# A change to a kernel

A Trainium2 kernel in raw Bass. Each change is traced through the code before it is run; then its result is given, and at the end why.

## The inputs

From the reference program:

~~~python
kernel_name = 'mk_seq_postln_d1_jaxref_r4_233e1b'
_drawn_inputs = setup_inputs
def setup_inputs(seed: int=0):
    np.random.seed(seed)
    _w = jnp.asarray
    def _L0_attn_setup():
        import jax, jax.numpy as jnp
        import numpy as np
        D_MODEL = 512
        HEADS = 16
        HEAD_DIM = D_MODEL // HEADS
        key = jax.random.key(seed)
        k1, k2, k3 = jax.random.split(key, 3)
        B, S = (1, 512)
        x = jax.random.normal(k1, (B, S, D_MODEL), dtype=jnp.float32)
        Wqkv_w = jax.random.normal(k2, (D_MODEL + 2 * HEAD_DIM, D_MODEL), dtype=jnp.float32) * D_MODEL ** (-0.5)
        Wqkv_b = jnp.zeros((D_MODEL + 2 * HEAD_DIM,), dtype=jnp.float32)
        out_w = jax.random.normal(k3, (D_MODEL, D_MODEL), dtype=jnp.float32) * D_MODEL ** (-0.5)
        out_b = jnp.zeros((D_MODEL,), dtype=jnp.float32)
        return {'x': x, 'Wqkv_w': Wqkv_w, 'Wqkv_b': Wqkv_b, 'out_w': out_w, 'out_b': out_b}
    _L0_attn_in = _L0_attn_setup()
    def _L0_ffn_setup():
        import jax, jax.numpy as jnp
        import numpy as np
        B, S, D, E, FF, TOPK = (4, 512, 512, 8, 128, 2)
        key = jax.random.key(seed)
        k0, k1, k2, k3, k4 = jax.random.split(key, 5)
        x = jax.random.normal(k0, (B, S, D), dtype=jnp.float32)
        router_w = jax.random.normal(k1, (E, D), dtype=jnp.float32) * 0.02
        w1 = jax.random.normal(k2, (E, D, FF), dtype=jnp.float32) * 0.02
        w2 = jax.random.normal(k3, (E, FF, D), dtype=jnp.float32) * 0.02
        w3 = jax.random.normal(k4, (E, D, FF), dtype=jnp.float32) * 0.02
        return {'x': x, 'router_w': router_w, 'w1': w1, 'w2': w2, 'w3': w3}
    _L0_ffn_in = _L0_ffn_setup()
    _d = {'L0_attn_x': _L0_attn_in['x'], 'L0_attn_Wqkv_w': _L0_attn_in['Wqkv_w'], 'L0_attn_Wqkv_b': _L0_attn_in['Wqkv_b'], 'L0_attn_out_w': _L0_attn_in['out_w'], 'L0_attn_out_b': _L0_attn_in['out_b'], 'L0_ffn_router_w': _L0_ffn_in['router_w'], 'L0_ffn_w1': _L0_ffn_in['w1'], 'L0_ffn_w2': _L0_ffn_in['w2'], 'L0_ffn_w3': _L0_ffn_in['w3']}
    _x0 = _d['L0_attn_x']
    _d['L0_attn_x'] = jax.random.normal(jax.random.fold_in(jax.random.key(seed), 1), (2, 2048, 512), dtype=_x0.dtype)
    del _x0
    return _d
def setup_inputs(seed=0):
    import zlib
    import numpy as np
    out = dict(_drawn_inputs(seed))
    spreads = {'L0_attn_Wqkv_b': (0.0, 0.1), 'L0_attn_out_b': (0.0, 0.1)}
    factors = {'L0_ffn_router_w': 3.723, 'L0_ffn_w1': 3.29, 'L0_ffn_w2': 3.215, 'L0_ffn_w3': 3.214}
    for name, (base, spread) in spreads.items():
        noise = np.random.default_rng([zlib.crc32(name.encode()), seed]).standard_normal(out[name].shape)
        drawn = base * np.exp(spread * noise) if base else spread * noise
        out[name] = jnp.asarray(drawn.astype(out[name].dtype))
    for name, factor in factors.items():
        out[name] = (out[name] * factor).astype(out[name].dtype)
    return out
~~~

## The kernel

This version passes the check below. Parts that the changes do not touch are left out, as marked.

~~~python
from contextlib import ExitStack, nullcontext
import concourse.bass as bass
from concourse import mybir
F32, F32R, BF16, U32 = mybir.dt.float32, mybir.dt.float32r, mybir.dt.bfloat16, mybir.dt.uint32
ACT, ALU, AX = mybir.ActivationFunctionType, mybir.AluOpType, mybir.AxisListType.X
P = 128
B, S, D = 2, 2048, 512
H, HD = 16, 32
E, FF = 8, 128
EPS = 1e-5
SCALE = HD ** -0.5
BT = 512
NG = S // BT
DC = D // P
TB = BT // P
NQ = S // P
HC = P // HD
HJ = H // HC
W = H * P
HW = W // 2
PAIR = 2 * P
NP = 6
LAG = 2
HIGH_LAG, LOW_LAG = 4, 5
WARM = 24
BOUND = 60.0
BOUND_KV = 1e9
EARLY, LATE = range(5), range(5, E)
TILES = [(q, k) for q in range(NQ) for k in [q] + list(range(q))]
FIRST = [TILES.index((q, q)) for q in range(NQ)]
LAST = [FIRST[q] + q for q in range(NQ)]
NT = len(TILES)
BY_PE = [0] + [1] * 9 + [2] * (NQ - 10)
ADDED = [t for q in range(NQ) for t in range(FIRST[q] + 1, LAST[q] + 1 - BY_PE[q])]
ADDS = len(ADDED)
PV_ORDER = [t for q in range(NQ) for t in
            ([FIRST[q] + 1, FIRST[q]] + list(range(FIRST[q] + 2, LAST[q] + 1)) if q % TB
             else range(FIRST[q], LAST[q] + 1))]
def den_lag(q):
    return 4 if q >= TB else 3
def split_at(q, lag):
    t = LAST[q] + den_lag(q) + lag
    return t if t <= LAST[q // TB * TB + TB - 1] else None
def normalised_at(g, t):
    return [q for q in range(TB * g, TB * g + TB - 1)
            if LAST[q] + (3 if g and q == TB * g else 4) == t]
def denominators_at(t):
    return [q for q in range(NQ) if LAST[q] + den_lag(q) == t]
def ring_of(g):
    uses = []
    for t in range(FIRST[TB * g], LAST[TB * g + TB - 1] + 1):
        uses += [("scores", 2 * t), ("scores", 2 * t + 1)]
        uses += [("den", q) for q in denominators_at(t) if q >= TB * g]
    return uses
RING = [ring_of(g) for g in range(NG)]
RING_AT = [{use: n for n, use in enumerate(RING[g])} for g in range(NG)]
def adds_until(t):
    return sum(a <= t for a in ADDED)
def left_to_pe(t):
    q = TILES[t][0]
    return t > LAST[q] - BY_PE[q] or FIRST[q] + 1 not in ADDED
CHUNKS = [[(c, min(BT, (q + 1) * P - c)) for c in range(0, (q + 1) * P, BT)] for q in range(NQ)]
BLOCK_MAXIMA = [sum(H * len(CHUNKS[q]) for q in range(TB * g, TB * (g + 1))) for g in range(NG)]
def build(nc, xT, x, wqkvT, bq, bvk, owT, ob, rT, w1, w2, w3, out):
    ctx = ExitStack()
    with ctx:
        def sb(name, shape, dt=F32):
            return ctx.enter_context(nc.sbuf_tensor(name, shape, dt))
        def sem(name):
            return ctx.enter_context(nc.semaphore(name))
# ... lines 71 to 89 left out
        q_hi = sb("q_hi", [P, 2, HJ, PAIR], F32R)
# ... lines 91 to 139 left out
        xT_raw = [res[i][:, :, :].rearrange("p t d -> p (t d)").rearrange("p (c t) -> p c t", c=DC) for i in range(2)]
        stack_rows = q_st[0][:, :, :].rearrange("p h n -> p (h n)").rearrange("p (n c t) -> p n c t", n=2, c=DC)
        xT_hi, xT_lo = stack_rows[:, 0], stack_rows[:, 1]
# ... lines 143 to 147 left out
        def half_of(t):
            return slice((t % 2) * P, (t % 2 + 1) * P)
        sc = ctx.enter_context(nc.psum_tensor("sc", [P, 3, 2, 512], F32))
        LOW = [sc[:, i // 2, i % 2, :] for i in range(6)]
        top = [ctx.enter_context(nc.psum_tensor(f"bank{i}", [P, 512], F32)) for i in (6, 7)]
# ... lines 153 to 172 left out
        projected = sem("projected")
        high_out = sem("high_out")
# ... lines 175 to 191 left out
        xT_high = sem("xT_high")
        xT_low = sem("xT_low")
        biased = sem("biased")
        outproj = sem("outproj")
        resid1 = sem("resid1")
# ... lines 197 to 203 left out
        part_done = sem("part_done")
        rpart_ready = sem("rpart_ready")
# ... lines 206 to 231 left out
        waited_apart = sem("waited_apart")
        GAIN = {
            xT_in: 16 * NG, res_in[0]: 16 * NG // 2, res_in[1]: 16 * NG // 2,
            **{stack_in[i][c]: 64 * NG for i in range(2) for c in range(HC)},
            stored[0]: 16 * TB * NG // 2, stored[1]: 16 * TB * NG // 2,
            projected: 5 * NG, high_out: 5 * NG, low_out: 5 * NG, kv_half: NG, kv_ready: NG, vT_turned: NG, v_ready: NG,
            scored: 2 * NT, exped: 2 * NT, masked: 2 * NQ, pv_done: NT, add_v: ADDS,
            summed: NQ, rden_ready: NQ, rden_few_ready: NQ, rden_turned: NQ,
            ctx_out: NQ, ctx_high: NQ, ctx_low: NQ,
            xT_high: NG, xT_low: NG, part_done: NG, rpart_ready: NG,
            prod_done: E * NG,
            biased: 16 * NG, outproj: TB * NG, resid1: TB * NG, mv_ready: 2 * NG, eps_in: 2 * NG,
            rstd_ready: 2 * NG, x1_ready: TB * NG, x1_turned: TB * NG, x1T_ready: TB * NG,
            x1Tb_ready: TB * NG, routed: NG, dtop_ready: NG, etop_ready: NG, ghl_ready: NG,
            gates_turned: NG, gT_ready: NG, up_done: E * NG, gate_done: E * NG,
            silu_done: E * NG, h_done: E * NG, down_done: TB * NG, resid2: TB * NG,
            out_ready: TB * NG, v_step: V_STEPS, guard_step: 4 * NG, squared: NG, normed: NG, norms_ready: NG, norms_turned: NG,
            top_ready: NG, verdict_ready: NG, max_scored: sum(BLOCK_MAXIMA),
            max_read: sum(BLOCK_MAXIMA), max_step: sum(map(max_steps, range(NG))), max_ready: NG,
        }
        def count(b, s, n):
            assert n > 0, (s, n)
            return b * GAIN[s] + n
        def if_more(eng, b, g):
            return eng.If(b < B - 1) if g + 1 == NG else nullcontext()
        def gate_bank(e):
            return top[(e + 1) % 2]
        def gates_bank():
            return top[0][0:3 * E, 0:BT // 2].bitcast(BF16)
        def q_bank(g, j):
            return LOW[j - 2] if g == 0 and j >= 2 else top[j % 2][:, :]
        def score_half(g, u):
            return sc[:, RING_AT[g]["scores", u] % 3, :, :]
        def den_bank(q):
            g = q // TB
            return sc[:, RING_AT[g]["den", q] % 3, 0, :] if q % TB < TB - 1 else top[0][:, :]
        def squares_bank(g):
            return LOW[5] if g == 0 else top[1]
        def spread_bank(c):
            return (LOW[2], LOW[3], LOW[4], top[0][:, :])[c]
        def spread_heads(c, n):
            return q_st[0][:, c * HJ + 2 * n:c * HJ + 2 * n + 2, :]
        def down_bank(g, t):
            return LOW[4 + t] if t < 2 else top[t - 2][:, :]
        block = ctx.enter_context(nc.Block())
        @block.sync
        def _(sp):
            for c in range(DC):
                sp.dma_start(xT_raw[0][:, c, :], xT[0, c * P:(c + 1) * P, 0:BT]).then_inc(first_in[c], 16)
            def load_x(seq, g):
                sp.dma_start(res[g % 2][:, :, :], x[seq, (g % NG) * BT:(g % NG + 1) * BT, :]
                             .rearrange("(t p) d -> p t d", p=P)).then_inc(res_in[g % 2], 16)
            def stack_queries(b, g, halves=range(2)):
                sp.wait_ge(low_out, count(b, low_out, 5 * (g + 1)))
                for half in halves:
                    for c in range(HC):
                        for part in range(4):
                            src = (q_hi, q_hi, q_lo, q_lo)[part]
                            sp.dma_start(
                                q_st[half][part * HD:(part + 1) * HD, c * HJ:(c + 1) * HJ, :].bitcast(F32),
                                src[c * HD:(c + 1) * HD, half, :, :].bitcast(F32),
                            ).then_inc(stack_in[half][c], 16)
            stack_queries(0, 0, halves=[1])
            load_x(0, 0)
            with sp.Fori(0, B) as b:
                def sequence_of(g):
                    return b if g < NG else nc.s_assert_within(
                        b + 1, 1, B - 1, skip_runtime_bounds_check_because="if_more is around it")
                def load_xT(g):
                    sp.dma_start(xT_raw[g % 2], xT[sequence_of(g), :, (g % NG) * BT:(g % NG + 1) * BT]
                                 .rearrange("(c p) t -> p c t", p=P)).then_inc(xT_in, 16)
                def store(g):
                    for t in range(TB):
                        sp.wait_ge(out_ready, count(b, out_ready, TB * g + t + 1))
                        sp.sem_inc(waited_apart, 1)
                        row = g * BT + t * P
                        sp.dma_start(out[b, row:row + P, :], res[g % 2][:, t, :]).then_inc(stored[g % 2], 16)
                for g in range(NG):
                    if g:
                        store(g - 1)
                    with if_more(sp, b, g):
                        if g:
                            sp.wait_ge(stored[(g + 1) % 2], count(b, stored[(g + 1) % 2], 16 * TB * ((g + 1) // 2)))
                            sp.sem_inc(waited_apart, 1)
                        load_xT(g + 1)
                        sp.wait_ge(xT_low, count(b, xT_low, g + 1))
                        sp.sem_inc(waited_apart, 1)
                        load_x(sequence_of(g + 1), g + 1)
                        stack_queries(b, g + 1)
                store(NG - 1)
                sp.wait_ge(stored[(NG - 1) % 2], count(b, stored[(NG - 1) % 2], GAIN[stored[(NG - 1) % 2]]))
                sp.sem_inc(waited_apart, 1)
            sp.wait_ge(stored[0], B * GAIN[stored[0]])
            sp.wait_ge(stored[1], B * GAIN[stored[1]])
        @block.gpsimd
        def _(pool):
            steps = [0]
            def step(ins):
                steps[0] += 1
                ins.then_inc(const_step, 1)
                pool.wait_ge(const_step, steps[0])
            nc.gpsimd.memset(rT_sb[:, :, :], 0.0).then_inc(rT_cleared, 1)
            step(nc.gpsimd.memset(ident[:, :], 0.0))
            step(nc.gpsimd.affine_select(out=ident[:, :], in_=ident[:, :], compare_op=ALU.not_equal, fill=1.0,
# ... lines 336 to 375 left out
            with pool.Fori(0, B) as b:
                def mask(q):
                    t = FIRST[q]
                    for half in range(2):
                        pool.wait_ge(exped, count(b, exped, 2 * t + half + 1))
                        pool.sem_inc(waited_apart, 1)
                        tile = prob[t % NP][:, half * HW:(half + 1) * HW].rearrange("p (h q) -> p h q", h=H // 2)
                        nc.gpsimd.affine_select(out=tile, in_=tile, compare_op=ALU.is_ge, fill=0.0, base=0,
                                                pattern=[[0, H // 2], [1, P]], channel_multiplier=-1).then_inc(masked, 1)
                def load_experts(part):
                    with pool.If(b < B - 1):
                        if part < 2:
                            dst, src = ((w1_sb, w1), (w3_sb, w3))[part]
                            for c in range(DC):
                                pool.dma_start(dst[:, :, c, :], src[:, c * P:(c + 1) * P, :]
                                               .rearrange("e p f -> p e f")).then_inc(experts_in, 16)
                        else:
                            pool.dma_start(w2_sb[:, :, :], w2.rearrange("e f d -> f e d")).then_inc(experts_in, 16)
                def add_bias(g):
                    pool.wait_ge(res_in[g % 2], count(b, res_in[g % 2], 16 * (g // 2 + 1)))
                    pool.sem_inc(waited_apart, 1)
                    pool.dma_start(res[g % 2][:, :, :],
                                   ob_sb[:, :].rearrange("p (t d) -> p t d", t=1).broadcast_to([P, TB, D]),
                                   accum_op=ALU.add).then_inc(biased, 16)
                def make_rstd(n):
                    pool.wait_ge(mv_ready, count(b, mv_ready, n))
                    pool.sem_inc(waited_apart, 1)
                    nc.gpsimd.tensor_scalar(rstd[:, :], mv[:, :, 1], EPS, None, ALU.add).then_inc(eps_in, 1)
                    pool.wait_ge(eps_in, count(b, eps_in, n))
                    nc.gpsimd.tensor_tensor(out=rstd[:, :], in0=rstd[:, :], in1=mhalf[:, :],
                                            op=ALU.pow).then_inc(rstd_ready, 1)
                for g in range(NG):
# ... lines 408 to 410 left out
                            make_rstd(2 * g)
                        if q == TB * g + 1:
                            add_bias(g)
                        if q == 2:
                            load_experts(0)
                        if q == 3:
                            load_experts(1)
                            load_experts(2)
                    with if_more(pool, b, g):
                        pool.wait_ge(xT_high, count(b, xT_high, g + 1))
                        nc.gpsimd.tensor_tensor(out=xT_lo, in0=xT_raw[(g + 1) % 2],
                                                in1=xT_hi.bitcast(F32), op=ALU.subtract).then_inc(xT_low, 1)
                    make_rstd(2 * g + 1)
                make_rstd(2 * NG)
        @block.scalar
        def _(act):
            for c in range(DC):
                act.dma_start(wq_raw[c], wqkvT[c * P:(c + 1) * P, :]).then_inc(first_in[c], 16)
            act.dma_start(bq_sb[:, :], bq).then_inc(biases_in, 16)
            act.dma_start(bvk_sb[:, :], bvk).then_inc(biases_in, 16)
            act.wait_ge(rT_cleared, 1)
            nc.scalar.activation(warm[:, :], rT_sb[:, 0, E:E + 2], ACT.Copy)
            for c in range(DC):
                act.wait_ge(first_in[c], 2 * 16)
                nc.scalar.activation(wq_hi[:, c, 0:D + 2 * HD], wq_raw[c], ACT.Copy).then_inc(first_high, 1)
                nc.scalar.activation(start_hi[:, c, :], xT_raw[0][:, c, :], ACT.Copy).then_inc(first_high, 1)
            act.dma_start(rT_sb[:, :, 0:E], rT.rearrange("(c p) e -> p c e", p=P)).then_inc(weights_in, 16)
            act.dma_start(ob_sb[:, :], ob.rearrange("(a n) -> a n", a=1).broadcast_to([P, D])).then_inc(weights_in, 16)
            act.dma_start(ow_raw, owT.rearrange("(c p) e -> p c e", p=P)).then_inc(weights_in, 16)
            act.wait_ge(const_step, 6 + 5)
            nc.scalar.activation(pick[:, :], pick_f, ACT.Copy).then_inc(pick_ready, 1)
            nc.scalar.activation(spread_sel[:, :], spread_f, ACT.Copy).then_inc(spread_ready, 1)
            act.wait_ge(biases_in, 2 * 16)
            def split_high_k(b, g):
                act.wait_ge(projected, count(b, projected, 5 * g + 1))
                nc.scalar.activation(kv_sum, LOW[4][0:2 * HD, :], ACT.Identity, bias=bvk_sb[:, :]).then_inc(kv_half, 1)
                act.wait_ge(kv_ready, count(b, kv_ready, g + 1))
                cols = slice((g % NG) * BT, (g % NG + 1) * BT)
                for part in (0, 2):
                    last = nc.scalar.activation(k_st[part * HD:(part + 1) * HD, cols], kT_sb, ACT.Copy)
                last.then_inc(high_out, 1)
            def square_kv(b, g):
                if g:
                    act.wait_ge(normed, count(b, normed, g))
                act.wait_ge(kv_ready, count(b, kv_ready, g + 1))
                nc.scalar.activation(squares_kv, kv_sum, ACT.Square)
            def split_high_q(b, g, j):
                act.wait_ge(projected, count(b, projected, 5 * g + 2 + j))
                nc.scalar.activation(q_hi[:, :, j, :], q_bank(g, j).rearrange("p (n t) -> p n t", n=2), ACT.Identity,
                                     bias=bq_sb[:, j:j + 1]).then_inc(high_out, 1)
            def square_q(b, g, j):
                act.wait_ge(high_out, count(b, high_out, 5 * g + 2 + j))
                ins = nc.scalar.activation(squares[:, j, :].rearrange("p (n t) -> p n t", n=2),
                                           q_hi[:, :, j, :].bitcast(F32), ACT.Square)
                if j == HJ - 1:
                    ins.then_inc(squared, 1)
            split_high_k(0, 0)
# ... lines 468 to 470 left out
            act.wait_ge(consts_ready, 1)
            nc.scalar.activation(gT[:, :], rden[:, :], ACT.Copy).then_inc(pick_ready, 1)
            for j in range(1, HJ):
                split_high_q(0, 0, j)
                square_q(0, 0, j)
                if j < HJ - 1:
                    part = slice((j - 1) * DC // 2, j * DC // 2)
                    act.wait_ge(weights_in, 3 * 16)
                    nc.scalar.activation(ow_hi[:, part, :], ow_raw[:, part, :], ACT.Copy).then_inc(ow_high, 1)
            for n, c in ((0, 0), (0, 1), (1, 0), (1, 1), (1, 2), (1, 3)):
                act.wait_ge(spread, HC * n + c + 1)
                nc.scalar.activation(spread_heads(c, n), spread_bank(c).rearrange("p (j t) -> p j t", j=2),
                                     ACT.Copy).then_inc(kept_by_act, 1)
            act.wait_ge(pick_ready, 2)
            with act.Fori(0, B) as b:
                def exp_tile(t):
                    q, _ = TILES[t]
                    if t >= NP:
# ... lines 489 to 492 left out
                        else:
                            act.wait_ge(add_v, count(b, add_v, adds_until(max(old, FIRST[TILES[old][0]] + 1))))
                    if q and q % TB == 0 and t == FIRST[q]:
                        act.wait_ge(h_done, count(b, h_done, E * (q // TB)))
# ... lines 497 to 500 left out
                                             scale=SCALE).then_inc(exped, 1)
                def split_high_context(g, t):
                    if t % 2 == 0:
                        for c in range(HC):
                            arrived = stack_in[t // 2][c]
                            act.wait_ge(arrived, count(b, arrived, 64 * (g + 1)))
                    act.wait_ge(ctx_out, count(b, ctx_out, TB * g + t + 1))
                    toks = slice(t * P, (t + 1) * P)
                    nc.scalar.activation(ctx_hi[:, t // 2, :, half_of(t)], ctxn[:, :, toks], ACT.Copy).then_inc(ctx_high, 1)
                def split_high_x(g):
                    act.wait_ge(xT_in, count(b, xT_in, 16 * g))
                    nc.scalar.activation(xT_hi, xT_raw[g % 2], ACT.Copy).then_inc(xT_high, 1)
                def keep_x1Tb(g):
                    for t in range(TB):
                        act.wait_ge(x1T_ready, count(b, x1T_ready, TB * g + t + 1))
                        nc.scalar.activation(x1Tb[:, :, t * P:(t + 1) * P], x1T[:, :, t * P:(t + 1) * P],
                                             ACT.Copy).then_inc(x1Tb_ready, 1)
                def finish(g):
                    for e in range(E):
                        act.wait_ge(up_done, count(b, up_done, E * g + e + 1))
                        if e >= 4:
                            act.wait_ge(prod_done, count(b, prod_done, E * g + e - 3))
                        nc.scalar.activation(silu[e % 4], LOW[2 * (e % 3)], ACT.Silu).then_inc(silu_done, 1)
                        if e == 0:
                            act.wait_ge(dtop_ready, count(b, dtop_ready, g + 1))
                            nc.scalar.activation(etop[:, :], dtop[:, :], ACT.Tanh, scale=0.5).then_inc(etop_ready, 1)
                        if e == 2:
                            act.wait_ge(gates_turned, count(b, gates_turned, g + 1))
                            nc.scalar.activation(gT[0:3 * E, :], gates_bank(), ACT.Copy).then_inc(gT_ready, 1)
                for g in range(NG):
                    t1 = LAST[TB * g + TB - 1]
                    for t in range(FIRST[TB * g], t1 + 1):
                        exp_tile(t)
                        for n in range(TB - 1):
                            if split_at(TB * g + n, HIGH_LAG) == t:
                                split_high_context(g, n)
                    for n in range(TB - 1):
                        if split_at(TB * g + n, HIGH_LAG) is None:
                            split_high_context(g, n)
                    with if_more(act, b, g):
                        split_high_x(g + 1)
                    split_high_context(g, TB - 1)
                    nc.scalar.activation(warm[:, 1:2], warm[:, 0:1], ACT.Silu)
                    with if_more(act, b, g):
                        split_high_k(b, g + 1)
                        square_kv(b, g + 1)
                        for j in range(3):
                            split_high_q(b, g + 1, j)
                            square_q(b, g + 1, j)
                    keep_x1Tb(g)
# ... lines 551 to 556 left out
        def _(dve):
            for c in range(DC):
# ... lines 559 to 561 left out
                nc.vector.tensor_tensor(wq_lo[:, c, :], wq_raw[c][:, 0:D], wq_hi[:, c, 0:D].bitcast(F32),
                                        ALU.subtract).then_inc(first_low, 1)
                dve.wait_ge(first_high, 2 * c + 2)
                nc.vector.tensor_tensor(start_lo[:, c, :], xT_raw[0][:, c, :], start_hi[:, c, :].bitcast(F32),
                                        ALU.subtract).then_inc(first_low, 1)
            dve.wait_ge(consts_ready, 1)
            dve.wait_ge(biases_in, 2 * 16)
            def add_kv(b, g):
                dve.wait_ge(kv_half, count(b, kv_half, g + 1))
                dve.sem_inc(waited_apart, 1)
                nc.vector.tensor_tensor(kv_sum, LOW[4][2 * HD:4 * HD, :], kv_sum, ALU.add).then_inc(kv_ready, 1)
            def split_low_k(b, g):
                cols = slice((g % NG) * BT, (g % NG + 1) * BT)
                dve.wait_ge(high_out, count(b, high_out, 5 * g + 1))
                for part in (1, 3):
                    last = nc.vector.tensor_tensor(k_st[part * HD:(part + 1) * HD, cols], kT_sb,
                                                   k_st[0:HD, cols].bitcast(F32), ALU.subtract)
                last.then_inc(low_out, 1)
            def split_low_q(b, g, j):
                dve.wait_ge(high_out, count(b, high_out, 5 * g + 2 + j))
                nc.vector.scalar_tensor_tensor(
                    out=q_lo[:, :, j, :], in0=q_bank(g, j).rearrange("p (n t) -> p n t", n=2),
                    scalar=bq_sb[:, j:j + 1], in1=q_hi[:, :, j, :].bitcast(F32), op0=ALU.add, op1=ALU.subtract).then_inc(low_out, 1)
            def keep_v(b, g):
                dve.wait_ge(vT_turned, count(b, vT_turned, g + 1))
                nc.vector.tensor_copy(v_sb[:, TB * (g % NG):TB * (g % NG + 1), :],
                                      LOW[5][:, 0:TB * HD].rearrange("p (t d) -> p t d", t=TB)).then_inc(v_ready, 1)
            def fold_norms(b, g):
                dve.wait_ge(normed, count(b, normed, g + 1))
                if g:
                    dve.wait_ge(norms_turned, count(b, norms_turned, g))
                    dve.sem_inc(waited_apart, 1)
                nc.vector.reduce_max(norms[:, :], squares_bank(g)[:, :], AX).then_inc(norms_ready, 1)
            def top_of_norms(b, g):
                dve.wait_ge(norms_turned, count(b, norms_turned, g + 1))
                dve.sem_inc(waited_apart, 1)
                nc.vector.tensor_copy(top_norms[0:1, 1:2], top[1][0:1, P - 1:P])
                nc.vector.reduce_max(top_norms[0:1, 0:1], top[1][0:1, 0:P - 1], AX).then_inc(top_ready, 1)
            def judge(b, g):
                done = [4 * g]
                def guard_link(ins):
                    done[0] += 1
                    ins.then_inc(guard_step, 1)
                    dve.wait_ge(guard_step, count(b, guard_step, done[0]))
                    dve.sem_inc(waited_apart, 1)
# ... lines 607 to 634 left out
            with dve.Fori(0, B) as b:
                steps = [0]
                def step(ins):
                    steps[0] += 1
                    ins.then_inc(v_step, 1)
                    dve.wait_ge(v_step, count(b, v_step, steps[0]))
                    dve.sem_inc(waited_apart, 1)
                def add(t):
                    q, _ = TILES[t]
                    acc = psum_k[q % 2]
                    dve.wait_ge(exped, count(b, exped, 2 * (t + 1)))
                    first = prob[(t - 1) % NP] if t - 1 == FIRST[q] else acc
                    if t - 1 == FIRST[q]:
                        dve.wait_ge(masked, count(b, masked, 2 * (q + 1)))
                        if q >= 3:
                            dve.wait_ge(summed, count(b, summed, q - 1))
                    else:
                        dve.wait_ge(add_v, count(b, add_v, adds_until(t) - 1))
                    nc.vector.tensor_tensor(acc[:, :], first[:, :], prob[t % NP][:, :], ALU.add).then_inc(add_v, 1)
                def row_maxima(g):
                    n, done = sum(BLOCK_MAXIMA[:g]), [sum(map(max_steps, range(g)))]
                    def max_link(ins):
                        done[0] += 1
                        ins.then_inc(max_step, 1)
                        dve.wait_ge(max_step, count(b, max_step, done[0]))
                        dve.sem_inc(waited_apart, 1)
# ... lines 661 to 681 left out
                def guard(g):
                    dve.wait_ge(verdict_ready, count(b, verdict_ready, g + 1))
                    dve.sem_inc(waited_apart, 1)
                    with dve.If(dve.value_load(no_shift[0:1, 0:1]) == 1):
                        dve.sem_inc(max_read, BLOCK_MAXIMA[g])
                        dve.sem_inc(max_step, max_steps(g))
                        dve.sem_inc(max_ready, 1)
                    with dve.Else():
                        row_maxima(g)
                def normalise_context(q):
                    if q:
                        dve.wait_ge(ctx_out, count(b, ctx_out, q))
                    dve.wait_ge(summed, count(b, summed, q + 1))
                    nc.vector.transpose(rden[:, :], den_bank(q)).then_inc(rden_ready, 1)
                    dve.wait_ge(rden_ready, count(b, rden_ready, q + 1))
                    nc.vector.reciprocal(rden_few[:, :], rden[:, :].rearrange("p (n f) -> p n f", f=HD)[:, :, 0]
                                         ).then_inc(rden_few_ready, 1)
                    dve.wait_ge(rden_few_ready, count(b, rden_few_ready, q + 1))
                    nc.vector.transpose(rden[:, :], rden_few[:, :].rearrange("p (n f) -> p n f", f=1)
                                        .broadcast_to([P, BT // HD, HD])).then_inc(rden_turned, 1)
                    dve.wait_ge(rden_turned, count(b, rden_turned, q + 1))
                    dve.wait_ge(pv_done, count(b, pv_done, LAST[q] + 1))
                    at = (q % TB) * P
                    nc.vector.tensor_tensor(ctxn[:, :, at:at + P],
                                            top[q % 2][:, :].rearrange("p (j q) -> p j q", j=HJ),
                                            rden[:, :].rearrange("p (j q) -> p j q", j=HJ),
                                            ALU.mult).then_inc(ctx_out, 1)
                def split_low_context(g, t):
                    dve.wait_ge(ctx_high, count(b, ctx_high, TB * g + t + 1))
                    toks = slice(t * P, (t + 1) * P)
                    nc.vector.tensor_tensor(ctx_lo[:, t // 2, :, half_of(t)], ctxn[:, :, toks],
                                            ctx_hi[:, t // 2, :, half_of(t)].bitcast(F32), ALU.subtract).then_inc(ctx_low, 1)
                def residual(g, t, src, done):
                    r = res[g % 2][:, t, :]
                    ins = nc.vector.tensor_tensor(r, src, r, ALU.add)
                    ins.then_inc(done, 1)
                    dve.wait_ge(done, count(b, done, TB * g + t + 1))
                    step(nc.vector.bn_stats(stats[:, t, :], r))
                    return nc.vector.bn_aggr(mv[:, t, :], stats[:, t, :])
                def normalise(g, n, done):
                    dve.wait_ge(rstd_ready, count(b, rstd_ready, n))
                    for t in range(TB):
                        r = res[g % 2][:, t, :]
                        nc.vector.tensor_scalar(r, r, mv[:, t, 0:1], rstd[:, t:t + 1],
                                                ALU.subtract, ALU.mult).then_inc(done, 1)
                def finish_attention(g):
                    for t in range(TB):
                        if t == 3:
                            with if_more(dve, b, g):
                                add_kv(b, g + 1)
                        dve.wait_ge(outproj, count(b, outproj, TB * g + t + 1))
                        if t == 0:
                            dve.wait_ge(biased, count(b, biased, 16 * (g + 1)))
                        last = residual(g, t, LOW[t], resid1)
                    last.then_inc(mv_ready, 1)
                    with if_more(dve, b, g):
                        split_low_k(b, g + 1)
                        split_low_q(b, g + 1, 0)
                    normalise(g, 2 * g + 1, x1_ready)
                    with if_more(dve, b, g):
                        keep_v(b, g + 1)
                        split_low_q(b, g + 1, 1)
                    for t in range(TB):
                        dve.wait_ge(x1_turned, count(b, x1_turned, TB * g + t + 1))
                        nc.vector.tensor_copy(x1T[:, :, t * P:(t + 1) * P],
                                              LOW[t].rearrange("p (c t) -> p c t", c=DC)).then_inc(x1T_ready, 1)
                    with if_more(dve, b, g):
                        split_low_q(b, g + 1, 2)
                        split_low_q(b, g + 1, 3)
                def times_linear(g, e):
                    dve.wait_ge(silu_done, count(b, silu_done, E * g + e + 1))
                    nc.vector.tensor_tensor(prod[e % 4], LOW[2 * (e % 3) + 1], silu[e % 4], ALU.mult).then_inc(prod_done, 1)
                def route(g):
                    dve.wait_ge(part_done, count(b, part_done, g + 1))
                    nc.vector.tensor_copy(rpart[:, :], top[0][:, :]).then_inc(rpart_ready, 1)
                    times_linear(g, 0)
                    dve.wait_ge(routed, count(b, routed, g + 1))
# ... lines 759 to 761 left out
                    step(ins)
                    nc.vector.tensor_tensor(dtop[:, :], top8[:, :, 1], top8[:, :, 0], ALU.subtract).then_inc(dtop_ready, 1)
                    for t in range(TB):
                        ins = nc.vector.max_index(tidx[:, t, :], top8[:, t, :], rsc[:, t, :])
# ... lines 766 to 799 left out
                def finish_experts(g):
                    for t in range(TB):
                        dve.wait_ge(down_done, count(b, down_done, TB * g + t + 1))
                        last = residual(g, t, down_bank(g, t), resid2)
                    last.then_inc(mv_ready, 1)
                    normalise(g, 2 * g + 2, out_ready)
                for g in range(NG):
# ... lines 807 to 812 left out
                            if split_at(TB * g + n, LOW_LAG) == t:
                                split_low_context(g, n)
                        for q in normalised_at(g, t):
                            normalise_context(q)
                        if t in ADDED:
                            add(t)
                    for n in range(TB - 1):
                        if split_at(TB * g + n, LOW_LAG) is None:
                            split_low_context(g, n)
                    normalise_context(TB * (g + 1) - 1)
                    split_low_context(g, 3)
                    finish_attention(g)
                    route(g)
                    experts(g)
                finish_experts(NG - 1)
                assert steps[0] == V_STEPS, steps[0]
        @block.tensor
        def _(pe):
            def product(dst, stationary, moving, c, cols):
                for n, (i, j) in enumerate(((0, 0), (1, 0), (0, 1))):
                    last = nc.tensor.matmul(dst, stationary[i][:, c, cols], moving[j][:, c, :],
                                            start=(c == 0 and n == 0), stop=(c == DC - 1 and n == 2))
                return last
            def product_kv(c, high_rows=xT_hi, low_rows=xT_lo):
                def high():
                    return nc.tensor.matmul(LOW[4], wq_hi[:, c, D:D + 4 * HD], high_rows[:, c, :],
                                            start=(c == 0), stop=(c == DC - 1))
                if c == 0:
                    high()
                last = nc.tensor.matmul(LOW[4][0:2 * HD, :], wq_hi[:, c, D:D + 2 * HD], low_rows[:, c, :],
                                        start=False, stop=False, skip_group_check=True)
                return high() if c else last
            def project_kv(b, g):
                pe.wait_ge(xT_low, count(b, xT_low, g))
                for c in range(DC):
                    last = product_kv(c)
                last.then_inc(projected, 1)
            def project_q(b, g, j):
                if j >= 2:
                    pe.wait_ge(low_out, count(b, low_out, 5 * g + j))
                else:
                    freed = (rden_ready, ctx_out)[j]
                    pe.wait_ge(freed, count(b, freed, TB * g))
                for c in range(DC):
                    last = product(q_bank(g, j), (wq_hi, wq_lo), (xT_hi, xT_lo), c, slice(j * P, (j + 1) * P))
                last.then_inc(projected, 1)
            def turn_v(b, g):
                pe.wait_ge(kv_ready, count(b, kv_ready, g + 1))
                pe.sem_inc(waited_apart, 1)
                for t in range(TB):
                    last = nc.tensor.transpose(LOW[5][:, t * HD:(t + 1) * HD],
                                               kv_sum[0:HD, t * P:(t + 1) * P], ident[0:HD, 0:HD])
                last.then_inc(vT_turned, 1)
            def turn_norms(b, g):
                pe.wait_ge(norms_ready, count(b, norms_ready, g + 1))
                pe.sem_inc(waited_apart, 1)
                nc.tensor.transpose(top[1][0:1, 0:P], norms[:, :], ident[:, :]).then_inc(norms_turned, 1)
            def sum_squares(b, g):
                pe.wait_ge(squared, count(b, squared, g + 1))
                rows = [squares_bank(g)[j * HD:(j + 1) * HD, :] for j in range(HJ)]
                for j in range(HJ):
                    nc.tensor.matmul(rows[j], head_pick[:, :], squares[:, j, :], start=True, stop=(j < HJ - 1))
                last = nc.tensor.matmul(rows[HJ - 1], kv_pick[:, :], squares_kv, start=False, stop=True)
                last.then_inc(normed, 1)
# ... lines 877 to 916 left out
            with pe.Fori(0, B) as b:
# ... lines 918 to 933 left out
                def ring_free(g, n):
                    if n >= 3:
                        kind, i = RING[g][n - 3]
                        if kind == "scores":
                            pe.wait_ge(exped, count(b, exped, i + 1))
                        else:
                            pe.wait_ge(rden_ready, count(b, rden_ready, i + 1))
# ... lines 941 to 980 left out
                def denominators(q):
                    if FIRST[q] + 1 in ADDED:
                        pe.wait_ge(add_v, count(b, add_v, adds_until(LAST[q])))
                    if q % TB == TB - 1:
                        pe.wait_ge(ctx_out, count(b, ctx_out, q))
                    else:
                        ring_free(q // TB, RING_AT[q // TB]["den", q])
                    parts = [prob[t % NP] for t in range(FIRST[q], LAST[q] + 1) if left_to_pe(t)]
                    if FIRST[q] + 1 in ADDED:
                        parts.append(psum_k[q % 2])
                    for n, src in enumerate(parts):
                        for c in range(HC):
                            last = nc.tensor.matmul(den_bank(q)[c * HD:(c + 1) * HD, :], ones[:, :],
                                                    src[:, c * BT:(c + 1) * BT],
                                                    start=(n == 0), stop=(n == len(parts) - 1))
                    last.then_inc(summed, 1)
# ... lines 997 to 1009 left out
                def attend_tiles(g, shift):
# ... lines 1011 to 1024 left out
                    project_out(g, 0)
                def project_out(g, t):
                    if t == 0:
                        pe.wait_ge(rden_ready, count(b, rden_ready, TB * g + TB - 1))
                    pe.wait_ge(ctx_low, count(b, ctx_low, TB * g + t + 1))
                    for c in range(DC):
                        last = product(LOW[t], (ctx_hi[:, t // 2], ctx_lo[:, t // 2]), (ow_hi, ow_lo), c, half_of(t))
                    last.then_inc(outproj, 1)
                def turn_x1(g):
                    for t in range(TB):
                        pe.wait_ge(x1_ready, count(b, x1_ready, TB * g + t + 1))
                        for c in range(DC):
                            last = nc.tensor.transpose(LOW[t][:, c * P:(c + 1) * P],
                                                       res[g % 2][:, t, c * P:(c + 1) * P], ident[:, :])
                        last.then_inc(x1_turned, 1)
                def finish_attention(g):
                    denominators(TB * (g + 1) - 1)
                    project_out(g, 1)
                    project_out(g, 2)
                    with if_more(pe, b, g):
                        project_kv(b, g + 1)
                    project_out(g, 3)
                    with if_more(pe, b, g):
                        project_q(b, g + 1, 0)
                        turn_v(b, g + 1)
                        project_q(b, g + 1, 1)
                        project_q(b, g + 1, 2)
                    turn_x1(g)
                    with if_more(pe, b, g):
                        project_q(b, g + 1, 3)
                def route(g):
                    pe.wait_ge(x1T_ready, count(b, x1T_ready, TB * (g + 1)))
                    with if_more(pe, b, g):
# ... lines 1058 to 1063 left out
                    for c in range(DC):
                        last = nc.tensor.matmul(top[0][c * HD:(c + 1) * HD, :], rT_sb[:, c, :], x1T[:, c, :],
                                                start=True, stop=True)
                    last.then_inc(part_done, 1)
                    pe.wait_ge(x1Tb_ready, count(b, x1Tb_ready, TB * (g + 1)))
                    up(g, 0)
                    with if_more(pe, b, g):
                        pe.wait_ge(low_out, count(b, low_out, 5 * (g + 2)))
                        pe.sem_inc(waited_apart, 1)
                        sum_squares(b, g + 1)
                    pe.wait_ge(rpart_ready, count(b, rpart_ready, g + 1))
                    for t in range(TB):
                        last = nc.tensor.matmul(top[0][:, t * E:(t + 1) * E], rpart[:, t * P:(t + 1) * P],
                                                fold_sel[:, :], start=True, stop=True)
                    last.then_inc(routed, 1)
                def up(g, e):
                    if e >= 3:
                        pe.wait_ge(prod_done, count(b, prod_done, E * g + e - 2))
                    for n, w in enumerate((w1_sb, w3_sb)):
                        for c in range(DC):
                            last = nc.tensor.matmul(LOW[2 * (e % 3) + n], w[:, e, c, :], x1Tb[:, c, :],
                                                    start=(c == 0), stop=(c == DC - 1))
                    last.then_inc(up_done, 1)
                def gate_rows(g, e):
                    if e >= 2:
                        pe.wait_ge(h_done, count(b, h_done, E * g + e - 1))
                    nc.tensor.matmul(gate_bank(e)[:, :], pick[:, e:e + 1].broadcast_to([P, P]), gT[:, :], start=True, stop=True).then_inc(gate_done, 1)
                def down(g, t, experts):
                    for e in experts:
                        if t == 0:
                            pe.wait_ge(h_done, count(b, h_done, E * g + e + 1))
                        last = nc.tensor.matmul(down_bank(g, t), hT[:, e, t * P:(t + 1) * P], w2_sb[:, e, :],
                                                start=(e == 0), stop=(e == E - 1))
                    if experts[-1] == E - 1:
                        last.then_inc(down_done, 1)
# ... lines 1099 to 1125 left out
                def finish_experts(g):
                    for t in range(TB):
                        down(g, t, LATE if t < 2 else range(E))
# ... lines 1129 to 1134 left out
V_STEPS = NG * (2 * TB + 10)
def max_steps(g):
    return 2 * H * TB
def kernel(L0_attn_x, L0_attn_Wqkv_w, L0_attn_Wqkv_b, L0_attn_out_w, L0_attn_out_b,
# ... lines 1139 to 1159 left out
    args = {n: nc.dram_tensor(f"in_{n}", a.shape, mybir.dt.from_np(a.dtype), kind="ExternalInput").ap()
            for n, a in arrays.items()}
    out = nc.dram_tensor("out_x", (B, S, D), F32, kind="ExternalOutput").ap()
# ... lines 1163 to 1166 left out
~~~

## The check

Each version is built for the chip and then run in the instruction-level simulator with its race detector on. The run must end, and the outputs must be finite and agree with the reference within bounds. A version can fail by a data race, a semaphore race, a deadlock, NaN or inf, wrong values, a read of memory that it has not written, or a refusal by the build. The simulator fills memory that was never written with NaN and refuses most reads of bytes that still belong to an earlier tile. The race detector takes semaphore waits and drains, with what follows from them, as order. Queue order serves between TensorE's matmuls and transposes, except in the row-tile case below; on another engine it does not order a compute instruction's write after an earlier compute instruction's read, whatever the distance. It also counts as data races, when nothing orders them, two engines on one PSUM bank and 32-partition quadrant, reads included; two matmuls from different row tiles of one tiling mode into one bank and quadrant; and two Pool instructions in which different Q7 cores both read or both write the same 16 partitions, the cores being counted from each operand's start partition. A wait on an engine's compute instruction covers its earlier compute instructions. Most reads of SBUF or PSUM bytes last written under another tensor's name are refused, padding included.

## Change 1, to the kernel above

~~~diff
--- before.py
+++ after.py
@@ -30,7 +30,7 @@
 FIRST = [TILES.index((q, q)) for q in range(NQ)]
 LAST = [FIRST[q] + q for q in range(NQ)]
 NT = len(TILES)
-BY_PE = [0] + [1] * 9 + [2] * (NQ - 10)
+BY_PE = [0 if q == 0 or q % TB == TB - 1 else 1 if q < 10 else 2 for q in range(NQ)]
 ADDED = [t for q in range(NQ) for t in range(FIRST[q] + 1, LAST[q] + 1 - BY_PE[q])]
 ADDS = len(ADDED)
 PV_ORDER = [t for q in range(NQ) for t in
@@ -238,7 +238,7 @@
             scored: 2 * NT, exped: 2 * NT, masked: 2 * NQ, pv_done: NT, add_v: ADDS,
             summed: NQ, rden_ready: NQ, rden_few_ready: NQ, rden_turned: NQ,
             ctx_out: NQ, ctx_high: NQ, ctx_low: NQ,
-            xT_high: NG, xT_low: NG, part_done: NG, rpart_ready: NG,
+            xT_high: DC * NG, xT_low: DC * NG, part_done: NG, rpart_ready: NG,
             prod_done: E * NG,
             biased: 16 * NG, outproj: TB * NG, resid1: TB * NG, mv_ready: 2 * NG, eps_in: 2 * NG,
             rstd_ready: 2 * NG, x1_ready: TB * NG, x1_turned: TB * NG, x1T_ready: TB * NG,
@@ -314,7 +314,7 @@
                             sp.wait_ge(stored[(g + 1) % 2], count(b, stored[(g + 1) % 2], 16 * TB * ((g + 1) // 2)))
                             sp.sem_inc(waited_apart, 1)
                         load_xT(g + 1)
-                        sp.wait_ge(xT_low, count(b, xT_low, g + 1))
+                        sp.wait_ge(xT_low, count(b, xT_low, DC * (g + 1)))
                         sp.sem_inc(waited_apart, 1)
                         load_x(sequence_of(g + 1), g + 1)
                         stack_queries(b, g + 1)
@@ -417,9 +417,10 @@
                             load_experts(1)
                             load_experts(2)
                     with if_more(pool, b, g):
-                        pool.wait_ge(xT_high, count(b, xT_high, g + 1))
-                        nc.gpsimd.tensor_tensor(out=xT_lo, in0=xT_raw[(g + 1) % 2],
-                                                in1=xT_hi.bitcast(F32), op=ALU.subtract).then_inc(xT_low, 1)
+                        for c in range(DC):
+                            pool.wait_ge(xT_high, count(b, xT_high, DC * g + c + 1))
+                            nc.gpsimd.tensor_tensor(out=xT_lo[:, c, :], in0=xT_raw[(g + 1) % 2][:, c, :],
+                                                    in1=xT_hi[:, c, :].bitcast(F32), op=ALU.subtract).then_inc(xT_low, 1)
                     make_rstd(2 * g + 1)
                 make_rstd(2 * NG)
         @block.scalar
@@ -507,9 +508,9 @@
                     act.wait_ge(ctx_out, count(b, ctx_out, TB * g + t + 1))
                     toks = slice(t * P, (t + 1) * P)
                     nc.scalar.activation(ctx_hi[:, t // 2, :, half_of(t)], ctxn[:, :, toks], ACT.Copy).then_inc(ctx_high, 1)
-                def split_high_x(g):
+                def split_high_x(g, c):
                     act.wait_ge(xT_in, count(b, xT_in, 16 * g))
-                    nc.scalar.activation(xT_hi, xT_raw[g % 2], ACT.Copy).then_inc(xT_high, 1)
+                    nc.scalar.activation(xT_hi[:, c, :], xT_raw[g % 2][:, c, :], ACT.Copy).then_inc(xT_high, 1)
                 def keep_x1Tb(g):
                     for t in range(TB):
                         act.wait_ge(x1T_ready, count(b, x1T_ready, TB * g + t + 1))
@@ -534,11 +535,12 @@
                         for n in range(TB - 1):
                             if split_at(TB * g + n, HIGH_LAG) == t:
                                 split_high_context(g, n)
+                        if FIRST[TB * g + TB - 1] <= t < FIRST[TB * g + TB - 1] + DC:
+                            with if_more(act, b, g):
+                                split_high_x(g + 1, t - FIRST[TB * g + TB - 1])
                     for n in range(TB - 1):
                         if split_at(TB * g + n, HIGH_LAG) is None:
                             split_high_context(g, n)
-                    with if_more(act, b, g):
-                        split_high_x(g + 1)
                     split_high_context(g, TB - 1)
                     nc.scalar.activation(warm[:, 1:2], warm[:, 0:1], ACT.Silu)
                     with if_more(act, b, g):
@@ -724,14 +726,17 @@
                         r = res[g % 2][:, t, :]
                         nc.vector.tensor_scalar(r, r, mv[:, t, 0:1], rstd[:, t:t + 1],
                                                 ALU.subtract, ALU.mult).then_inc(done, 1)
+                def begin_residuals(g):
+                    dve.wait_ge(biased, count(b, biased, 16 * (g + 1)))
+                    for t in range(2):
+                        dve.wait_ge(outproj, count(b, outproj, TB * g + t + 1))
+                        residual(g, t, LOW[t], resid1)
                 def finish_attention(g):
-                    for t in range(TB):
+                    for t in range(2, TB):
                         if t == 3:
                             with if_more(dve, b, g):
                                 add_kv(b, g + 1)
                         dve.wait_ge(outproj, count(b, outproj, TB * g + t + 1))
-                        if t == 0:
-                            dve.wait_ge(biased, count(b, biased, 16 * (g + 1)))
                         last = residual(g, t, LOW[t], resid1)
                     last.then_inc(mv_ready, 1)
                     with if_more(dve, b, g):
@@ -819,6 +824,7 @@
                     for n in range(TB - 1):
                         if split_at(TB * g + n, LOW_LAG) is None:
                             split_low_context(g, n)
+                    begin_residuals(g)
                     normalise_context(TB * (g + 1) - 1)
                     split_low_context(g, 3)
                     finish_attention(g)
@@ -843,7 +849,7 @@
                                         start=False, stop=False, skip_group_check=True)
                 return high() if c else last
             def project_kv(b, g):
-                pe.wait_ge(xT_low, count(b, xT_low, g))
+                pe.wait_ge(xT_low, count(b, xT_low, DC * g))
                 for c in range(DC):
                     last = product_kv(c)
                 last.then_inc(projected, 1)
@@ -1038,14 +1044,15 @@
                                                        res[g % 2][:, t, c * P:(c + 1) * P], ident[:, :])
                         last.then_inc(x1_turned, 1)
                 def finish_attention(g):
+                    with if_more(pe, b, g):
+                        project_kv(b, g + 1)
+                    project_out(g, 1)
                     denominators(TB * (g + 1) - 1)
-                    project_out(g, 1)
                     project_out(g, 2)
                     with if_more(pe, b, g):
-                        project_kv(b, g + 1)
+                        project_q(b, g + 1, 0)
                     project_out(g, 3)
                     with if_more(pe, b, g):
-                        project_q(b, g + 1, 0)
                         turn_v(b, g + 1)
                         project_q(b, g + 1, 1)
                         project_q(b, g + 1, 2)
~~~

### Trace

1. The hunks, in order.
 - `BY_PE`: 0 for q = 0, 3, 7, 11, 15; it alters `ADDED`, `ADDS`, `adds_until`, `left_to_pe`, and so `add_v`, `psum_k`, `prob`.
 - `GAIN`: `xT_high` and `xT_low` go to `DC * NG`.
 - SP: `load_x` waits for `DC * (g + 1)` on `xT_low`.
 - Pool: the `xT_lo` subtraction becomes four, one per chunk c.
 - ACT: `split_high_x(g, c)` handles one chunk, at the first four tiles of the block's last query tile; it writes `xT_hi`, a view of `q_st[0]`.
 - DVE: `begin_residuals` takes t = 0, 1 (LOW[0], LOW[1], `res`, `stats`, `mv`) ahead of the last `normalise_context`.
 - PE: the `project_kv` wait is rescaled. In `finish_attention`, `project_kv` goes first, `project_out(g, 1)` precedes `denominators`, and `project_q(b, g + 1, 0)` precedes `project_out(g, 3)`.

2. `BY_PE` by hand. q=0: no added tile. q=1: FIRST 1, LAST 2, `range(2, 2)` is empty, so all go to PE. q=2: `range(4, 5)` gives tile 4, and PE keeps 5. q=3: FIRST 6, LAST 9, tiles 7, 8, 9 are added, and tile 6 enters as `first`. `left_to_pe` is then false for all of 6..9 and `parts` is `[psum_k[1]]`. For q=15 (120..135) it gives 121..135. Each tile is counted once. `denominators` waits `adds_until(LAST[q])`; DVE issues `add(LAST[q])` in its tile loop, before `begin_residuals`. No cycle.

3. Does the next sequence overwrite `prob` slots that DVE now reads? Tile 135 sits in slot 3. ACT's `keep_x1Tb(3)` waits `x1T_ready`, incremented by DVE after that add, and a wait on a compute instruction covers the engine's earlier compute instructions. Closed. The slot wait within a sequence is partly left out; its printed arm, `adds_until(max(old, ...))`, follows the new list.

4. The counts of `xT_high`/`xT_low`. For g=0 ACT increments at t=6, 7, 8, 9, reaching 4; Pool waits 1, 2, 3, 4; PE's `project_kv(b, 1)` waits `DC * 1` = 4; SP waits 4. For g=2, Pool waits 9..12 and PE waits 12. For g=3 everything is under `if_more`, with total 16 = `DC * NG`. Each semaphore has one incrementing engine. The counts agree.

5. May `xT_hi` overwrite `q_st[0]` before the block ends? `q_st` is split into halves of `PAIR` = 256 tokens, so half 0 serves the first two query tiles. The first write follows `exp_tile(FIRST[TB*g+3])`, whose scores PE issues after all scores of half 0; the Trainium skill's TensorE page says matmuls complete in program order. The body of `scores` and the start of `exp_tile` are left out, but the printed layout fits. Pool's `xT_lo` follows `xT_high`, so it inherits that order.

6. Can ACT's earlier `xT_in` wait deadlock? `load_xT(g+1)` needs block g-1 stored, hence `out_ready`, which needs Pool's `make_rstd(2 * g)`. Pool reaches that after masks needing `exped` no later than the tile ACT has just issued. The exact DVE and Pool positions are partly left out; nothing printed needs a later tile. `load_x` overwrites the raw chunk only after all four subtractions, which follow ACT's reads.

7. `begin_residuals`. It needs `outproj` at TB*g+2. PE gives it from `project_out(g, 1)`, which needs `ctx_low` at TB*g+2; both low splits are issued by DVE before this point. `project_kv`, now in front, waits only on `xT_low`, which Pool raises behind ACT's `xT_high`; nothing printed there needs DVE work after this point. `residual` waits on `resid1`, then on `v_step`, so `stats` and `mv` are rewritten after earlier DVE reads of them. Steps are still four per pass. `mv_ready` stays on t=3. Closed.

8. `project_kv` writes LOW[4] earlier. `project_out(g, 0)` has waited `rden_ready` at TB*g+3, so the ring's denominator banks are read out. The score banks need the last `exped`, which the PV matmuls take in `attend_tiles`, partly left out. For g=0 the `xT_low` wait covers tile 9 by itself. Nothing printed breaks this.

9. `project_q(b, g + 1, 0)` before `project_out(g, 3)`. Its result goes to top[0] after `rden_ready` TB*(g+1), so the bank is free. What follows its `projected`? ACT: `act.wait_ge(projected, count(b, projected, 5 * g + 2 + j))`, then `nc.scalar.activation(q_hi[:, :, j, :], ...)`. For block 1, j=0, the wait is 7: five from block 0, one from `project_kv`, one from `project_q(0)`. ACT then writes both 256-token halves of `q_hi[:, :, 0, :]`.

10. Does anything still read those bytes? `project_out(g, 3)` reads `ctx_hi[:, 1]`, `half_of(3)`, for c = 0..3. The definition of `ctx_hi` is left out. Its indexing `[:, t // 2, :, half_of(t)]` has exactly the shape of `q_hi`, `[P, 2, HJ, PAIR]`. Before writing it, `split_high_context` waits `stack_in[t // 2][c]`, the completion of the DMAs that read `q_hi[..., half, ...]` and `q_lo`. That wait makes sense if `ctx_hi` occupies `q_hi`, with `ctx_lo` in `q_lo`. The alias is an inference, but a strong one.

11. With the alias, is the ACT write ordered after `project_out(g, 3)`? Between `split_high_context(g, 3)` and `split_high_q(b, g + 1, 0)`, ACT waits on `projected` 5(g+1)+1, `kv_ready`, `normed` and `projected` 5(g+1)+2. `kv_ready` comes from `add_kv`, issued at t == 3 before DVE's wait for the fourth `outproj`; it covers only `project_out(g, 2)`. `normed` belongs to the previous block. Both `projected` increments are on matmuls issued before `project_out(g, 3)`. Nothing covers that last projection. Before the change, `project_q` stood after it, so `projected` carried the order.

12. Does `q_lo` meet the same fate? `split_low_q(b, g + 1, 0)` runs on DVE after `residual` t=3, which waits the fourth `outproj`. That side is ordered, so the exposed pair is ACT's `q_hi[:, :, 0, :]` write against PE's c=0 read of `ctx_hi[:, 1, 0, 128:256]`, already in b=0, g=0.

13. Weighing. Counts, denominators, early splits and residuals close on printed lines. The swap of `project_q` 0 with `project_out` 3 removes the only order between ACT's new high queries and the last read of the high context. If the buffers are one, the detector sees an unordered pair on every schedule. A data race is expected; the remaining doubt is the unprinted definition of `ctx_hi`.

Verdict before the run: it fails with a data race (chance of passing: 15 in 100).

### Result

The version failed with a data race.

~~~text
RaceCondition: Single-core race (core 0)
WRITE(q_hi) without proper synchronization with prior op READ(q_hi) which is PE instruction #269, but this WRITE is only synchronized with PE instructions through #266.
Prior Instruction I-13250 :  PE Matmult out=[dt.float32@sc_set+1536:[[3072, 128], [1, 512]]] in=[dt.float32r@ow_lo_set:[[2048, 128], [1, 512]], dt.float32r@q_hi_set+1152:[[2048, 128], [1, 128]]] start_tensor_calc=False stop_tensor_calc=False tile_size=(128, 128) tile_position=(0, 0) 
Current Instruction I-1113 : ACT Activation wait:S[projected]>=R[Activation_tmp_1110] out=[dt.float32r@q_hi_set:[[2048, 128], [1024, 2], [1, 256]]] in=[dt.float32@bank6_set:[[512, 128], [1, 512]], dt.float32@bq_sb_set:[[4, 128], [1, 1]], 1, 0] func=ActivationFunctionType.Identity  update:S[high_out]++1
~~~

## Why change 1 failed

Another version passed the same check. Against the failing version:

~~~diff
--- before.py
+++ after.py
@@ -456,6 +456,8 @@
                 act.wait_ge(kv_ready, count(b, kv_ready, g + 1))
                 nc.scalar.activation(squares_kv, kv_sum, ACT.Square)
             def split_high_q(b, g, j):
+                if g and j == 0:
+                    act.wait_ge(outproj, count(b, outproj, TB * g))
                 act.wait_ge(projected, count(b, projected, 5 * g + 2 + j))
                 nc.scalar.activation(q_hi[:, :, j, :], q_bank(g, j).rearrange("p (n t) -> p n t", n=2), ACT.Identity,
                                      bias=bq_sb[:, j:j + 1]).then_inc(high_out, 1)
~~~

`ctx_hi` shares its bytes with `q_hi`: the message prints the read of the projection's stationary operand as `q_hi_set+1152`. In elements that is half 1 (1024), j = 0, column 128, which is `ctx_hi[:, 1, 0, 128:256]` in `project_out(g, 3)`. Its output, `sc_set+1536`, is `LOW[3]`, and `ow_lo_set` makes it the third matmul of `product`.

The change put `project_q(b, g + 1, 0)` before `project_out(g, 3)`. ACT's `split_high_q(b, g + 1, 0)` waits for the `projected` of that first product, then writes `q_hi[:, :, 0, :]`. That wait covers PE only through #266, likely the last matmul of `project_q`; the read is #269. ACT's `kv_ready` wait reaches only the third `outproj`. In the earlier order `projected` came after the last projection.

The rule is the check's: semaphore waits make order, and a wait on an engine's compute instruction covers its earlier compute instructions, not later ones.

The repair's `act.wait_ge(outproj, count(b, outproj, TB * g))`, with `g` already the next block, waits for all four projections. It is a cure: `project_out(g, 3)` needs nothing that ACT does after this point.

A chip is exposed too. The Trainium skill's overview calls unsynchronised concurrent access a real hazard: late reads would take new queries for context. Not run.

The trace in hindsight. The forecast was right. Steps 9 to 11 decided it: ACT's `projected` waits stop at `project_q` 0, and `kv_ready` "covers only `project_out(g, 2)`". Step 12 named the exposed pair, and the offset recounts to it: 1024 + 0 + 128 = 1152. 

Step 10 inferred the alias from shape and from the `stack_in` wait, because the definition of `ctx_hi` is left out; the message settles that. Steps 5, 6 and 8 leaned on left-out parts: `scores` and `exp_tile` in step 5, the DVE and Pool loops in step 6, `attend_tiles` in step 8. The failing run stopped at the race, but the repaired version passed with the rest of the change unmentioned by the diff, so the doubts about `xT_hi`, the `xT_in` wait and `LOW[4]` did not fail the check.

To carry over. When a matmul group is moved ahead of another on TensorE, list every wait on its completion semaphore and ask which reads of the overtaken group those waits used to cover. Include reads through a second name for the same bytes, such as `ctx_hi` over `q_hi` here.
